# Graph network with relational, query-gated and attention layers on 256 nodes

A Trainium2 kernel in Tile, and a series of changes to it. Each change is traced through the code, then its result is given.

In the products with weights each fp32 operand is kept as a float32r high part and a low part, and such a product is three matmuls into PSUM for each `kc`. Weights stream through `prefetch`, which keeps two staged in `wst` tiles (two slots in `ws`), `feed`, which splits one into `wh`/`wl` (four slots each in `wp`), and `take`, which hands them out in order. `queries` projects the query embeddings into the DRAM tile `self.T`, and `rgcn` aggregates over relations. `gate` runs 96 turns in which `pump` advances the generators in `fill` and `settle` runs their deferred evacuations. Semaphores are generated from the recorded tile accesses; from `k.ordered = True` to `k.ordered = False` the instructions are also kept in program order, while outside that part ready work may be reordered.

## The inputs

The reference program's inputs, by name, type and shape:

~~~text
x: float32 [256, 768]
src: int32 [4352]
dst: int32 [4352]
edge_type_3: int32 [4352]
edge_type_4: int32 [4352]
L0_gnn_query_embs: float32 [8, 64, 768]
L0_gnn_W_rel1: float32 [3, 768, 768]
L0_gnn_W_root1: float32 [768, 768]
L0_gnn_b1: float32 [768]
L0_gnn_W_rel2: float32 [3, 768, 768]
L0_gnn_W_root2: float32 [768, 768]
L0_gnn_b2: float32 [768]
L0_gnn_Wg: float32 [768, 1536]
L0_gnn_bg: float32 [768]
L0_gnn_Wq: float32 [768, 1536]
L0_gnn_bq: float32 [768]
L1_gnn_W1: float32 [4, 768, 768]
L1_gnn_root1: float32 [768, 768]
L1_gnn_b1: float32 [768]
L1_gnn_W2: float32 [4, 768, 768]
L1_gnn_root2: float32 [768, 768]
L1_gnn_b2: float32 [768]
L1_gnn_W3: float32 [4, 768, 768]
L1_gnn_root3: float32 [768, 768]
L1_gnn_b3: float32 [768]
L2_gnn_W1: float32 [768, 256]
L2_gnn_a_src1: float32 [4, 64]
L2_gnn_a_dst1: float32 [4, 64]
L2_gnn_b1: float32 [256]
L2_gnn_W2: float32 [256, 256]
L2_gnn_a_src2: float32 [1, 256]
L2_gnn_a_dst2: float32 [1, 256]
L2_gnn_b2: float32 [256]
L2_gnn_Wm1: float32 [256, 256]
L2_gnn_bm1: float32 [256]
L2_gnn_Wm2: float32 [256, 768]
L2_gnn_bm2: float32 [768]
L3_gnn_W1: float32 [768, 768]
L3_gnn_a_src1: float32 [8, 96]
L3_gnn_a_dst1: float32 [8, 96]
L3_gnn_b1: float32 [768]
L3_gnn_W2: float32 [768, 768]
L3_gnn_a_src2: float32 [1, 768]
L3_gnn_a_dst2: float32 [1, 768]
L3_gnn_b2: float32 [768]
~~~

## The kernel

This version passes the check below. Parts that the changes do not touch are left out, as marked.

~~~python
from collections import deque
from contextlib import ExitStack
import numpy as np
import concourse.bass as bass
import concourse.tile as tile
from concourse import mybir
F32 = mybir.dt.float32
FR = mybir.dt.float32r
BF = mybir.dt.bfloat16
I32 = mybir.dt.int32
AF = mybir.ActivationFunctionType
OP = mybir.AluOpType
AX = mybir.AxisListType
N, D, E = 256, 768, 4352
KC = D // 128
NE = E // 128
CB = 384
BIASES = ["L0_gnn_b1", "L0_gnn_b2", "L0_gnn_bg", "L0_gnn_bq", "L1_gnn_b1", "L1_gnn_b2",
          "L1_gnn_b3", "L2_gnn_bm1", "L2_gnn_bm2"]
MARKS = []
GATE_LAG, GATE_HOLD = 3, 2
GATE_FILL, GATE_OUT, GATE_POOL = (8, 3.1, 1.7), 53, (0,)
def half(mh):
    return slice(mh * 128, mh * 128 + 128)
class Ordered:
    def __init__(self, net, engine):
        self.net, self.engine = net, engine
    def __getattr__(self, name):
        f = getattr(self.engine, name)
        def call(*a, **kw):
            r = f(*a, **kw)
            if self.net.ordered:
                self.net.tc.keep_in_program_order(r)
            return r
        return call
class Engines:
    def __init__(self, net, nc):
        for n in ("tensor", "vector", "scalar", "gpsimd", "sync"):
            setattr(self, n, Ordered(net, getattr(nc, n)))
class Net:
    def __init__(self, ctx, tc, d):
# ... lines 42 to 44 left out
        pool = lambda name, bufs, **kw: ctx.enter_context(tc.tile_pool(name=name, bufs=bufs, **kw))
# ... lines 46 to 54 left out
    def mark(self, name):
        MARKS.append((int(self.tc.nc.get_next_instruction_name().split('-')[1]), name))
    def psum(self):
        self.psv.close()
        self.pv = self.psv.enter_context(self.tc.tile_pool(name="psv", bufs=1, space=bass.MemoryType.PSUM))
    def pa(self):
        return self.pv.tile([128, 1024], F32, name="pA", bufs=3)
    def p1(self):
        return self.pv.tile([128, 512], F32, name="pS", bufs=6)
    def pb(self):
        return self.ps.tile([128, 512], F32, name="pB", bufs=2)
    def accs(self, mhs=(0, 1)):
        return {m: [self.p1()[:, :CB] for _ in range(2)] for m in mhs}
    def nat(self, tags=("nh", "nl")):
        return tuple(self.act.tile([128, 2, D], FR, name=n, tag=n) for n in tags)
    def split(self, hi, lo, src, relu=False, eng="av"):
        nc = self.nc
        hf = hi.bitcast(F32)
        if relu:
            nc.scalar.activation(hi, src, AF.Relu)
            nc.vector.scalar_tensor_tensor(lo, src, 0.0, hf, op0=OP.max, op1=OP.subtract)
            return
        if eng[0] == "a":
            nc.scalar.activation(hi, src, AF.Copy)
        else:
            nc.vector.tensor_copy(hi, src)
        (nc.vector if eng[1] == "v" else nc.gpsimd).tensor_tensor(lo, src, hf, OP.subtract)
    def constants(self):
        nc, d, c = self.nc, self.d, self.const
        st = self.act.tile([128, 2 * D], F32, name="h")
        self.ident = c.tile([128, 128], F32, name="ident")
        nc.scalar.dma_start(out=self.ident, in_=d["c_ident"])
        self.red = c.tile([128, 32], F32, name="red")
# ... lines 88 to 94 left out
        self.E = c.tile([96, 512], FR, name="E")
        nc.scalar.activation(self.E, st[:96, :512], AF.Copy)
        self.bsel = c.tile([48, 16], FR, name="bsel")
        nc.vector.tensor_copy(self.bsel, st[:48, 512:528])
        self.identr = c.tile([128, 128], FR, name="identr")
        nc.vector.tensor_copy(self.identr, self.ident)
        self.identb = c.tile([128, 128], BF, name="identb")
        nc.vector.tensor_copy(self.identb, self.ident)
        self.bh = c.tile([48, D], FR, name="bh")
        nc.vector.memset(self.bh.bitcast(F32), 0.0)
        self.split(self.bh[:16], self.bh[32:48], bs)
        self.ones = c.tile([128, 1], F32, name="ones")
        nc.vector.memset(self.ones, 1.0)
    def bias(self, out, name, c0, c1):
        i = BIASES.index(name)
        self.nc.tensor.matmul(out, self.bsel[:, i:i + 1].to_broadcast([48, 128]), self.bh[:, c0:c1],
                              start=True, stop=False)
    def bias_all(self, acc, name):
        for mh in acc:
            for cb in range(2):
                self.bias(acc[mh][cb], name, cb * CB, cb * CB + CB)
    def feed_parts(self, eng="av", parts=1):
        if not self.staged and not self.stream:
            return []
        todo = deque()
        self.fed.append((todo, {}))
        def step(i):
            def f():
                t = self.splitting(todo)
                a = t["a"]
                n = -(-a // parts)
                k = slice(i * n, min(i * n + n, a))
                if k.stop > k.start:
                    self.split(t["h"][:, k], t["l"][:, k], t["st"][:, k], eng=eng)
                if i == parts - 1:
                    self.prefetch()
            return f
        todo.extend(step(i) for i in range(parts))
        return [lambda: todo and todo.popleft()()] * parts
    def splitting(self, todo):
        t = next(t for q, t in self.fed if q is todo)
        if not t:
            self.prefetch()
            st, a, c = self.staged.popleft()
            h, l = (self.wp.tile([128, 2 * D], FR, name=n, tag=n)[:, :a * c].rearrange("p (a c) -> p a c", c=c)
                    for n in ("wh", "wl"))
            t.update(st=st, a=a, h=h, l=l)
        return t
    def feed(self, eng="av", parts=1):
        for f in self.feed_parts(eng, parts):
            f()
    def prefetch(self):
        while self.stream and len(self.staged) < 2:
            ap = self.stream.popleft()
            a, c = ap.shape[1], ap.shape[2]
            st = self.ws.tile([128, 2 * D], F32, name="wst", tag="wst")[:, :a * c].rearrange("p (a c) -> p a c", c=c)
            self.nc.sync.dma_start(out=st, in_=ap)
            self.staged.append((st, a, c))
    def take(self, n=1):
        out = []
        for _ in range(n):
            if not self.fed:
                self.feed()
            todo, t = self.fed[0]
            while todo:
                todo.popleft()()
            self.fed.popleft()
            out.append([(t["h"][:, j], t["l"][:, j]) for j in range(t["a"])])
        return out
# ... lines 164 to 180 left out
    def dense(self, *a, **kw):
        for _ in self.dense_gen(*a, **kw):
            pass
    def dense_gen(self, acc, th, tl, w, start, stop, mhs=(0, 1), cbs=(0, 1), cw=CB, feed=False):
        nc = self.nc
        for i, g in enumerate(w):
# ... lines 187 to 199 left out
    def tr_tiles(self, kcs=KC, tags=("th", "tl")):
        return tuple(self.act.tile([128, kcs, N], FR, name=n, tag=n) for n in tags)
    def transpose(self, t, nh, nl, kcs=KC, mhs=(0, 1), psum=None):
        nc = self.nc
        th, tl = t
        kg = min(3, kcs)
        for k in range(0, kcs, kg):
            for mh in mhs:
                p = (psum or self.pb)()[:, :kg * 128].rearrange("p (k m) -> p k m", m=128)
                for j in range(kg):
                    fs = half(k + j)
                    self.nc.tensor.matmul(p[:, j], nh[:, mh, fs], self.identr, start=True, stop=False)
                    self.nc.tensor.matmul(p[:, j], nl[:, mh, fs], self.identr, start=False, stop=True)
                self.split(th[:, k:k + kg, half(mh)], tl[:, k:k + kg, half(mh)], p)
        return t
    def evac(self, t, acc, mh):
        for cb in range(2):
            cs = slice(cb * CB, cb * CB + CB)
            self.split(t[0][:, mh, cs], t[1][:, mh, cs], acc[mh][cb], relu=True)
    def layernorm(self, x, out, mh, y):
        nc = self.nc
        nh, nl = out
        st = self.sm.tile([128, 2, 6], F32, name="ln_st")
        for i in range(2):
            nc.vector.bn_stats(st[:, i], x[:, mh, i * CB:i * CB + CB])
        mv = self.sm.tile([128, 2], F32, name="ln_mv")
        nc.vector.bn_aggr(mv, st)
        r = self.sm.tile([128, 3], F32, name="ln_r")
        v, z, t = (r[:, i:i + 1] for i in range(3))
        nc.vector.tensor_scalar(v, mv[:, 1:2], 1e-5, None, op0=OP.add)
        zi = z.bitcast(I32)
        nc.vector.tensor_scalar(zi, v.bitcast(I32), 1, None, op0=OP.arith_shift_right)
        nc.vector.tensor_scalar(zi, zi, -1.0, 1597463007.0, op0=OP.mult, op1=OP.add)
        for _ in range(4):
            nc.vector.scalar_tensor_tensor(t, z, v, z, op0=OP.mult, op1=OP.mult)
            nc.vector.tensor_scalar(t, t, -0.5, 1.5, op0=OP.mult, op1=OP.add)
            nc.vector.tensor_tensor(z, z, t, OP.mult)
        nc.vector.tensor_scalar(y, x[:, mh], mv[:, 0:1], z, op0=OP.subtract, op1=OP.mult)
        self.split(nh[:, mh], nl[:, mh], y, relu=True)
    def edges_load(self):
        nc, d = self.nc, self.d
        e = self.cp.tile([128, 4, NE], I32, name="e_i")
        for i, n in enumerate(("src", "dst", "edge_type_3", "edge_type_4")):
            nc.sync.dma_start(out=e[:, i], in_=d[n].rearrange("(p c) -> p c", c=NE))
        self.ef = self.cp.tile([128, 4, NE], F32, name="e_f")
        nc.vector.tensor_copy(self.ef, e)
        io_i = self.cp.tile([128, N], I32, name="io_i")
        nc.gpsimd.iota(io_i, pattern=[[1, N]], base=0, channel_multiplier=0)
        self.io = self.cp.tile([128, N], BF, name="io")
        nc.vector.tensor_copy(self.io, io_i)
    def edges(self):
        nc = self.nc
        f, io = self.ef, self.io
        w = self.cp.tile([128, 3, NE], F32, name="e_w")
        t = self.cp.tile([128, NE], F32, name="e_t")
# ... lines 255 to 258 left out
        ns = self.cp.tile([128, NE], F32, name="e_ns")
        nc.vector.tensor_scalar(ns, f[:, 0], -1.0, None, op0=OP.mult)
        V, B = [], []
        p = [self.pa() for _ in range(2)]
        for hf in range(2):
            c0, c1 = hf * NE // 2, (hf + 1) * NE // 2
            for c in range(c0, c1):
                os_ = self.cp.tile([128, N], BF, name="oh_s", bufs=2)
                od = self.cp.tile([128, 3, N], BF, name="oh_d", bufs=2)
                if c % 2:
                    ot = self.cp.tile([128, N], BF, name="oh_t", bufs=2)
# ... lines 270 to 280 left out
            v = pool.tile([128, 2, 3, N], F32, name=f"cv{hf}")
            b = pool.tile([128, 2, 3, N], F32, name=f"cb{hf}")
# ... lines 283 to 304 left out
        self.tot = self.ck.tile([128, 2, N], F32, name="tot")
        tmp = self.cp.tile([128, 2, N], F32, name="c_tmp")
# ... lines 307 to 309 left out
        c32 = self.ck.tile([128, 2, N], F32, name="c32")
# ... lines 311 to 314 left out
    def adj_tiles(self, R):
        return [self.aj.tile([128, 2, R, N], FR, name=n, tag=n) for n in ("ah", "al")]
    def adjacency(self, cs, tmp, per=None):
        nc = self.nc
        R = len(cs)
# ... lines 320 to 327 left out
        inv = self.sm.tile([128, 4 * R], F32, name="inv", bufs=1)
        nc.vector.tensor_scalar(inv[:, ::2], p[:, :4 * R:2], 1.0, None, op0=OP.max)
        nc.vector.reciprocal(inv[:, ::2], inv[:, ::2])
        for r, c in enumerate(cs):
# ... lines 332 to 335 left out
            a = tmp.tile([128, 2, N], F32, name="an")
            nc.vector.tensor_tensor(a, c, p[:, None, :].to_broadcast([128, 2, N]), OP.mult)
            if per is None:
                self.split(ah[:, :, r], al[:, :, r], a)
            else:
                h = tmp.tile([128, 2, N], FR, name="ahr", bufs=2)
                l = tmp.tile([128, 2, N], FR, name="alr", bufs=2)
                self.split(h, l, a)
                per(r, h, l)
        if per is None:
            return ah, al
    def counts_late(self):
        nc = self.nc
        self.a4 = [self.dram.tile([128, 2, 4, N], F32, name=f"a4{i}") for i in range(2)]
        def put(r, ah, al):
            nc.sync.dma_start(out=self.a4[0][:, :, r], in_=ah.bitcast(F32))
            nc.sync.dma_start(out=self.a4[1][:, :, r], in_=al.bitcast(F32))
        self.adjacency(self.c4, self.lt, per=put)
        self.cnt = self.const.tile([128, 2, N], F32, name="cnt")
# ... lines 355 to 359 left out
        nc.scalar.activation(self.cnt, p.rearrange("p (a b) -> p a b", b=N), AF.Copy)
    def adj4(self):
        t = self.adj_tiles(4)
        for a, src in zip(t, self.a4):
            self.nc.gpsimd.dma_start(out=a, in_=src.bitcast(FR))
        return t
    def aggregate(self, nh, nl, adj, Y, R):
        nc = self.nc
        ah, al = adj
        Yh, Yl = Y
        RN = R * N
        for k in range(KC):
            fs = half(k)
            for b0 in range(0, RN, 512):
                b1 = min(b0 + 512, RN)
                o = self.p1()[:, :b1 - b0]
                for sh in range(2):
                    hs = ah[:, sh].rearrange("p r n -> p (r n)")[:, b0:b1]
                    ls = al[:, sh].rearrange("p r n -> p (r n)")[:, b0:b1]
                    nc.tensor.matmul(o, nh[:, sh, fs], hs, start=sh == 0, stop=False)
                    nc.tensor.matmul(o, nh[:, sh, fs], ls, start=False, stop=False)
                    nc.tensor.matmul(o, nl[:, sh, fs], hs, start=False, stop=sh == 1)
                self.split(Yh[:, k, b0:b1], Yl[:, k, b0:b1], o)
    def rgcn(self, x, bias, adj, R, early=(0,), fill=None, tr=("th", "tl"), prev=None):
        Y = (self.yp.tile([128, KC, R * N], FR, name="Yh"), self.yp.tile([128, KC, R * N], FR, name="Yl"))
        t = self.tr_tiles(tags=tr)
        if prev:
            self.join(t, x, *prev)
        else:
            self.transpose(t, *x, mhs=early)
        acc = self.accs(early)
        self.bias_all(acc, bias)
        late = tuple(m for m in (0, 1) if m not in early)
        w = self.take(3)
        self.dense(acc, *t, w, False, False, mhs=early, feed=not late)
        self.aggregate(*x, adj, Y, R)
        if late:
            self.transpose(t, *x, mhs=late)
            a2 = self.accs(late)
            self.bias_all(a2, bias)
            acc.update(a2)
            self.dense(acc, *t, w, False, False, mhs=late, feed=True)
        for r in range(R):
            y = [a[:, :, r * N:(r + 1) * N] for a in Y]
            w = self.take(3)
            if r < R - 1:
                self.dense(acc, *y, w, False, False, feed=True)
            if fill:
                fill(r)
        self.dense(acc, *y, w, False, True, mhs=(0,))
        return acc, self.dense_gen(acc, *y, w, False, True, mhs=(1,))
    def join(self, t, x, acc, rest, feeds=3):
        self.evac(x, acc, 0)
        for _ in range(2):
            next(rest)
        self.transpose(t, *x, mhs=(0,))
        for i in range(3):
            if i < feeds:
                self.feed(self.eng)
            for _ in range(2):
                next(rest, None)
        self.evac(x, acc, 1)
    def queries(self):
        nc, d = self.nc, self.d
        self.T = self.dram.tile([8, 96, 4 * D], F32, name="T_scr")
        qh = self.qp.tile([128, KC, 512], FR, name="qh")
        ql = self.qp.tile([128, KC, 512], FR, name="ql")
        for k in range(0, KC, 2):
            s = self.ws.tile([128, 2 * D], F32, name="wst", tag="wst")[:, :1024].rearrange("p (a c) -> p a c", c=512)
            nc.sync.dma_start(out=s, in_=d["qT"][:, k:k + 2])
            self.split(qh[:, k:k + 2], ql[:, k:k + 2], s, eng="ap")
        for cb in range(3):
            w, = self.take()
            gh = self.qp.tile([128, 8, 4, 32], FR, name="gh", bufs=2)
            gl = self.qp.tile([128, 8, 4, 32], FR, name="gl", bufs=2)
            for t in range(4):
                ts = half(t)
                p = self.pb()[:, :256]
                self.bias(p, "L0_gnn_bg", cb * 256, cb * 256 + 256)
                for kc in range(KC):
                    h, l = w[kc]
                    nc.tensor.matmul(p, qh[:, kc, ts], h, start=False, stop=False)
                    nc.tensor.matmul(p, qh[:, kc, ts], l, start=False, stop=False)
                    nc.tensor.matmul(p, ql[:, kc, ts], h, start=False, stop=kc == KC - 1)
                self.split(gh[:, :, t], gl[:, :, t], p.rearrange("p (a b) -> p a b", b=32))
            for i, g in enumerate((gh, gl)):
                nc.sync.dma_start(out=self.T[:, 64 + i * 16:80 + i * 16, cb * 1024:(cb + 1) * 1024],
                                  in_=g.rearrange("p a t f -> p (a t f)").bitcast(F32))
            self.feed(self.eng)
    def product(self, p, th, tl, mh, w, start):
        nc = self.nc
        for kc in range(KC):
            h, l = w[kc]
            for n, (x, y) in enumerate(((th, h), (th, l), (tl, h))):
                nc.tensor.matmul(p, x[:, kc, half(mh)], y, start=start and kc == 0 and n == 0, stop=kc == KC - 1 and n == 2)
                if kc < KC - 1 or n < 2:
                    yield
    def gate_hg(self, mh, t, w, gp, T, done):
        nc = self.nc
        for c in range(3):
            p = self.pb()[:, :256]
            yield from self.product(p, *t, mh, w[c], True)
            def evac(c=c, p=p):
                hc = gp.tile([128, 256], F32, name="hc", bufs=2)
# ... lines 464 to 466 left out
                if b0 in T:
                    for a in (0, 4):
                        o = [T[b0][i * 32:i * 32 + 32, c * 1024 + a * 128:c * 1024 + (a + 4) * 128].rearrange(
                            "p (a t f) -> p a t f", t=4, f=32) for i in range(2)]
                        self.split(o[0], o[1], v[:32, a:a + 4].to_broadcast([32, 4, 4, 32]))
                    b0 += 1
                v = v.to_broadcast([128, 8, 4, 32])
                if c % 2:
                    g = [self.act.tile([128, 8, 4, 32], FR, name=n, tag=n) for n in ("nh", "nl")]
                else:
                    g = gp.tile([128, 2, 8, 4, 32], FR, name="g", tag="g")
                    g = [g[:, 0], g[:, 1]]
                self.split(g[0], g[1], v, eng="vp")
                for i in range(2):
                    nc.sync.dma_start(out=self.T[b0:mh * 4 + 4, i * 32:i * 32 + 32, c * 1024:(c + 1) * 1024],
                                      in_=g[i][b0 % 4 * 32:].rearrange("p a t f -> p (a t f)").bitcast(F32))
                if mh == 1:
                    done()
            yield evac
    def gate_top(self, at, t, done):
        nc = self.nc
        for c in range(3):
            w, = self.take()
            cs = slice(c * 256, c * 256 + 256)
            for mh in range(2):
                p = self.pb()[:, :256]
                self.bias(p, "L0_gnn_bq", cs.start, cs.stop)
                yield from self.product(p, *t, mh, w, False)
                def evac(p=p, mh=mh, cs=cs):
                    nc.scalar.activation(at[:, mh, cs], p, AF.Copy)
                    if mh == 1:
                        done()
                yield evac
    def gate_out(self, mh, h, at, q, w, gp, outs, resid, psum, done=None):
        nc = self.nc
        ms = half(mh)
        ts = []
        for c in range(4):
            if c < 3:
                p = psum()
                for i in range(2):
                    k = 2 * c + i
                    nc.tensor.matmul(p[:, half(i)], q[0][:, k, ms], self.identr, start=True, stop=False)
                    nc.tensor.matmul(p[:, half(i)], q[1][:, k, ms], self.identr, start=False, stop=True)
                def evac(p=p, c=c):
                    t = gp.tile([128, 256], F32, name="g_t", bufs=2)
                    nc.scalar.activation(t, p[:, :256], AF.Tanh)
                    nc.gpsimd.tensor_tensor(t, t, h[:, mh, c * 256:c * 256 + 256], OP.subtract)
                    ts.append(t)
                yield evac
            if c > 0:
                acc = psum()[:, :256]
                yield from self.product(acc, *q, mh, w[c - 1], True)
                def evac(c=c - 1, acc=acc):
                    cs = slice(c * 256, c * 256 + 256)
                    a = gp.tile([128, 256], F32, name="g_a", bufs=2)
                    nc.vector.tensor_tensor(a, acc, at[:, mh, cs], OP.add)
                    nc.scalar.activation(a, a, AF.Sigmoid)
                    nc.vector.tensor_tensor(a, a, ts[c], OP.mult)
                    nc.vector.tensor_tensor(a, a, h[:, mh, cs], OP.add)
                    if resid is None:
                        self.split(outs[0][:, mh, cs], outs[1][:, mh, cs], a)
                    else:
                        nc.vector.tensor_tensor(resid[:, mh, cs], resid[:, mh, cs], a, OP.add)
                    if done:
                        done(c)
                yield evac
    def gate(self, prev, gp, resid=None, half_done=None):
        nc, d = self.nc, self.d
        acc, rest = prev
        fill, deferred, pieces = [], [], deque()
        T, Q, P, qi, qt, wq, outs = {}, {}, {}, {}, [], [], []
        clock = [0]
        def pump(n):
            while n > 0 and fill:
                e = next(fill[0], self)
                if e is self:
                    fill.pop(0)
                    continue
                n -= 1
                if e:
                    deferred.append(e)
                    break
            return n
        def settle():
            while deferred:
                deferred.pop(0)()
        def load(b, r0=0):
            T[b] = gp.tile([96, 4 * D], FR, name="T", bufs=2)
            nc.gpsimd.dma_start(out=T[b][r0:], in_=self.T[b, r0:].bitcast(FR))
            Q[b] = gp.tile([128, 24, 16], F32, name="Q", bufs=2)
            nc.sync.dma_start(out=Q[b], in_=d["qP"][b])
        def more():
            pieces.extend((clock[0] + GATE_LAG, f) for f in self.feed_parts("vp", 3))
        def reduce(g, l):
            b, cg, lh = g // 4, g // 2 % 2, g % 2
            if g % 4 == 0 and l == 0:
                qi[b] = self.pb()
            Pv = P[g].rearrange("p (c j) l n -> p c j l n", j=4)
            for j in range(4):
                o = qi[b][j * 32:j * 32 + 32, :384].rearrange("p (c l n) -> p c l n", l=2, n=32)[:, cg * 3:cg * 3 + 3]
                nc.tensor.matmul(o, self.red, Pv[:, :, j, l:l + 2], start=g % 4 == 0 and l == 0,
                                 stop=g % 4 == 3 and l == 6, tile_position=(0, j * 32), skip_group_check=True)
            if g % 4 == 3 and l == 6:
                def evac():
                    if not qt:
                        qt.extend(self.tr_tiles(tags=("nh", "nl")))
                    qv = qi[b][:, :384].rearrange("p (c l n) -> p c l n", l=2, n=32)
                    q2 = self.sm.tile([128, KC, 32], F32, name="q2", bufs=2)
                    nc.scalar.activation(q2, qv[:, :, 0], AF.Copy)
                    nc.vector.tensor_tensor(q2, q2, qv[:, :, 1], OP.add)
                    ns = slice(b * 32, b * 32 + 32)
                    self.split(qt[0][:, :, ns], qt[1][:, :, ns], q2)
                deferred.append(evac)
        warm = self.sm.tile([128, 1], F32, name="warm", bufs=1)
        nc.scalar.activation(warm, self.ones, AF.Sigmoid)
        load(0, 64)
        x = self.nat()
        t = self.tr_tiles()
        self.join(t, x, acc, rest, 2)
        h = self.act.tile([128, 2, D], F32, name="h")
        at = gp.tile([128, 2, D], F32, name="at")
# ... lines 589 to 591 left out
        wg = self.take(3)
        fill += [self.gate_hg(0, t, wg, gp, T, None), self.gate_hg(1, t, wg, gp, {}, more), self.gate_top(at, t, more)]
        more()
        pump(18)
        settle()
        self.transpose(t, *x, mhs=(1,), psum=self.p1)
        pump(18)
        self.psum()
        todo, due, hold = [], 0., 0
        for i in range(96):
            clock[0] = i
            g, s = i // 3, i % 3
            b, cg, lh = g // 4, g // 2 % 2, g % 2
            if s == 0:
                P[g] = gp.tile([128, 12, 8, 32], F32, name="P", tag="P", bufs=3)
            p = self.pa()
            for j in range(4):
                fb = cg * 12 + s * 4 + j
                nc.tensor.matmul(p[:, j * 256:j * 256 + 256], T[b][:, half(fb)],
                                 self.E[:, lh * 256:lh * 256 + 256], start=True, stop=True)
            settle()
            o = P[g][:, s * 4:s * 4 + 4]
            f0 = cg * 12 + s * 4
            qa = Q[b][:, f0:f0 + 4, lh * 8:lh * 8 + 8][:, :, :, None].to_broadcast([128, 4, 8, 32])
            if s in GATE_POOL:
                nc.scalar.activation(o.rearrange("p a l n -> p (a l n)"), p, AF.Sigmoid)
                nc.gpsimd.tensor_tensor(o, o, qa, OP.mult)
            else:
                nc.scalar.activation(p, p, AF.Sigmoid)
                nc.vector.tensor_tensor(o, p.rearrange("p (a l n) -> p a l n", a=4, n=32), qa, OP.mult)
            if i == 5 or i % 12 == 1 and 0 < b < 7:
                load(b + 1)
            if pieces and pieces[0][0] <= i:
                pieces.popleft()[1]()
            if s == 2:
                todo += [(g, l) for l in (0, 2, 4, 6)]
            n = 2
            while todo and (n and i >= 3 * todo[0][0] + 2 + GATE_LAG and i >= hold):
                g2, l2 = todo.pop(0)
                reduce(g2, l2)
                n -= 1
                if g2 % 4 == 3 and l2 == 6:
                    hold = i + GATE_HOLD
            if i == GATE_OUT:
                if resid is None:
                    outs.extend(self.nat(("th", "tl")))
                wq += self.take(3)
                fill.append(self.gate_out(0, h, at, qt, wq, gp, outs, resid, self.pb))
            due = min(due + (GATE_FILL[0] if i < 5 else GATE_FILL[1] if i < GATE_OUT else GATE_FILL[2]), 9)
            if due >= 1 and i < 95:
                n = int(due)
                due -= n - pump(n)
        settle()
        for a in todo:
            reduce(*a)
        settle()
        while fill:
            pump(10 ** 6)
            settle()
        self.psum()
        if half_done:
            half_done(h[:, 0])
        fill.append(self.gate_out(1, h, at, qt, wq, gp, outs, resid, self.p1, lambda c: self.feed(self.eng)))
        last = []
        while fill:
            pump(10 ** 6)
            for f in last:
                f()
            last, deferred[:] = deferred[:], []
        for f in last:
            f()
        self.h = h
        return outs
    def att_vec(self, ap, asrc, adst, H, tmp):
        nc = self.nc
        kcs, cols = ap.shape[1], ap.shape[2]
        C = cols // H
        ab = tmp.tile([128, 2, cols], F32, name="att_b", tag="att_b")
        for i, a in enumerate((asrc, adst)):
            nc.gpsimd.dma_start(out=ab[:, i], in_=a.rearrange("h c -> (h c)")[None, :].to_broadcast([128, cols]))
        wa = tmp.tile([128, kcs, 2 * H], F32, name="att_w", tag="att_w")
        yield
        for k in range(kcs):
            if k % 2 == 0:
                s = tmp.tile([128, 2, cols], F32, name="att_s", tag="att_s")
                nc.gpsimd.dma_start(out=s, in_=ap[:, k:k + 2])
                yield
            ts = []
            for i in range(2):
                t = tmp.tile([128, cols], F32, name="att_t", tag="att_t", bufs=2)
                nc.gpsimd.tensor_tensor(t, s[:, k % 2], ab[:, i], OP.mult)
                ts.append(t)
            yield
            for i in range(2):
                nc.vector.tensor_reduce(wa[:, k, i * H:(i + 1) * H], ts[i].rearrange("p (h c) -> p h c", c=C),
                                        AX.X, OP.add)
        i = len(self.wa)
        h = self.const.tile([128, kcs, 2 * H], FR, name=f"wah{i}")
        l = self.const.tile([128, kcs, 2 * H], FR, name=f"wal{i}")
        self.split(h, l, wa)
        self.wa.append((h, l))
    def bcast(self, ap, pool, name):
        t = pool.tile([128, ap.shape[0]], F32, name=name)
        self.nc.sync.dma_start(out=t, in_=ap[None, :].to_broadcast([128, ap.shape[0]]))
        return t
    def gat(self, t, w, wa, cols, H, cnt, neg, pool, emit):
        nc = self.nc
        C = cols // H
        th, tl = t
        w = [g for a in w for g in a]
        kcs = len(w)
        ats = self.sm.tile([128, 2, 2 * H], F32, name="ats", bufs=1)
        ad2 = self.sm.tile([128, 2, H], F32, name="ad2", bufs=1)
        p = self.pb()
        for mh in range(2):
            o = p[:, mh * 2 * H:(mh + 1) * 2 * H]
            for kc in range(kcs):
                for n, (x, y) in enumerate(((th, wa[0]), (th, wa[1]), (tl, wa[0]))):
                    nc.tensor.matmul(o, x[:, kc, half(mh)], y[:, kc], start=kc == 0 and n == 0,
                                     stop=kc == kcs - 1 and n == 2)
        nc.vector.tensor_copy(ats, p[:, :4 * H].rearrange("p (m h) -> p m h", m=2))
        nc.vector.tensor_scalar(ad2, ats[:, :, H:], 0.2, None, op0=OP.mult)
        C2 = C + 2
        hh = pool.tile([128, 2, H, C2], FR, name="hh", tag="hh")
        hl = pool.tile([128, 2, H, C2], FR, name="hl", tag="hl")
# ... lines 717 to 721 left out
        def project(c0, mh):
            p = self.pb()[:, :cw]
            for kc in range(kcs):
                for n, (x, y) in enumerate(((th, w[kc][0]), (th, w[kc][1]), (tl, w[kc][0]))):
                    nc.tensor.matmul(p, x[:, kc, half(mh)], y[:, c0:c0 + cw], start=kc == 0 and n == 0,
                                     stop=kc == kcs - 1 and n == 2)
            if H > 1:
                hs = slice(c0 // C, (c0 + cw) // C)
                self.split(hh[:, mh, hs, :C], hl[:, mh, hs, :C], p.rearrange("p (h c) -> p h c", c=C))
            else:
                self.split(hh[:, mh, 0, c0:c0 + cw], hl[:, mh, 0, c0:c0 + cw], p)
        Ph = pool.tile([128, H, 2, N], FR, name="Ph", tag="Ph")
        Pl = pool.tile([128, H, 2, N], FR, name="Pl", tag="Pl")
        hp = min(H, 2)
        def weights(h0):
            ab = [self.p1().rearrange("p (h s) -> p h s", s=N)[:, :hp] for _ in range(2)]
            es = []
            for dh in range(2):
# ... lines 740 to 746 left out
                m = self.sm.tile([128, 4, hp], F32, name="g_m", bufs=3)
# ... lines 748 to 751 left out
                e = pool.tile([128, hp, N], F32, name="g_e", tag="g_e", bufs=4)
                q = pool.tile([128, hp, N], F32, name="g_q", tag="g_q", bufs=2)
# ... lines 754 to 762 left out
        def turn(h0, es):
            for h in range(hp):
                pt = self.pb().rearrange("p (s d) -> p s d", d=N)
                for dh in range(2):
                    for sh in range(2):
                        nc.tensor.transpose(pt[:, sh, half(dh)], es[dh][:, h, half(sh)], self.ident)
                self.split(Ph[:, h0 + h], Pl[:, h0 + h], pt)
# ... lines 770 to 794 left out
        rzs = [self.sm.tile([128, H], F32, name="g_rz") for _ in range(2)]
# ... lines 796 to 808 left out
    def mask(self, cnt, pool):
        t = pool.tile([128, 2, N], BF, name="neg")
        self.nc.vector.tensor_scalar(t, cnt, 0.0, -1e30, op0=OP.is_equal, op1=OP.mult)
        return t
    def residual(self, X, acc):
        for mh in range(2):
            for cb in range(2):
                x = X[:, mh, cb * CB:cb * CB + CB]
                self.nc.vector.tensor_tensor(x, acc[mh][cb], x, OP.add)
    def layer2(self, X):
        nc, d, tc = self.nc, self.d, self.tc
        with tc.tile_pool(name="l2", bufs=1) as pool:
            b1, b2 = self.bcast(d["L2_gnn_b1"], pool, "b1"), self.bcast(d["L2_gnn_b2"], pool, "b2")
            cnt = pool.tile([128, 2, N], F32, name="cnt2")
# ... lines 823 to 828 left out
            h = self.act.tile([128, 2, D], F32, name="h")
# ... lines 830 to 832 left out
            for i, (n, H, b) in enumerate((("L2_gnn_W1", 4, b1), ("L2_gnn_W2", 1, b2))):
                x = self.nat()
                def emit(dh, c0, p, rz):
                    hs, cc = p.shape[1], p.shape[2]
                    s = slice(c0, c0 + hs * cc)
                    r = pool.tile([128, hs, cc], F32, name="g_r", tag="g_r", bufs=2)
                    rf = r.rearrange("p h c -> p (h c)")
                    if H == 1:
                        nc.vector.scalar_tensor_tensor(rf, p[:, 0], rz, b[:, s], op0=OP.mult, op1=OP.add)
                    else:
                        nc.vector.tensor_tensor(r, p, rz[:, :, None].to_broadcast([128, hs, cc]), OP.mult)
                        nc.vector.tensor_tensor(rf, rf, b[:, s], OP.add)
                    self.split(x[0][:, dh, s], x[1][:, dh, s], rf, relu=True)
# ... lines 846 to 859 left out
    def layer3(self, X):
        nc, d, tc = self.nc, self.d, self.tc
        out = d["out"]
        with tc.tile_pool(name="l3", bufs=1) as pool:
# ... lines 864 to 866 left out
            h = self.act.tile([128, 2, D], F32, name="h")
# ... lines 868 to 871 left out
            def emit1(dh, c0, p, rz):
                hs, cc = p.shape[1], p.shape[2]
                s = slice(c0, c0 + hs * cc)
                r, m, e = (pool.tile([128, hs, cc], F32, name=f"g_r{i}", tag=f"g_r{i}", bufs=2)[:] for i in range(3))
# ... lines 876 to 884 left out
            self.gat(t, self.take(3), self.wa[2], D, 8, self.cnt, neg, pool, emit1)
            t = self.transpose(self.tr_tiles(), *x)
            def emit2(dh, c0, p, rz):
                s = slice(c0, c0 + p.shape[2])
                r = pool.tile([128, p.shape[2]], F32, name="g_o", tag="g_o", bufs=2)
                nc.vector.scalar_tensor_tensor(r, p[:, 0], rz, b2[:, s], op0=OP.mult, op1=OP.add)
                nc.vector.tensor_tensor(r, r, X[:, dh, s], OP.add)
                nc.sync.dma_start(out=out[half(dh), s], in_=r)
            self.gat(t, self.take(3), self.wa[3], D, 1, self.cnt, neg, pool, emit2)
    def out(self, t):
        self.nc.sync.dma_start(out=self.d["out"].rearrange("(m p) f -> p m f", p=128), in_=t)
    def relu(self, prev):
        for _ in prev[1]:
            pass
        h = self.act.tile([128, 2, D], F32, name="h")
        for mh in range(2):
            for cb in range(2):
                self.nc.scalar.activation(h[:, mh, cb * CB:cb * CB + CB], prev[0][mh][cb], AF.Relu)
        return h
def body(tc, d, upto=99):
    MARKS.clear()
    with ExitStack() as ctx:
# ... lines 907 to 910 left out
        k.plan()
        k.eng = "ap"
        k.aj = ctx.enter_context(tc.tile_pool(name="aj", bufs=1))
        ck = ExitStack()
        k.ck = ck.enter_context(tc.tile_pool(name="ck", bufs=1, side="right"))
        X = k.act.tile([128, 2, D], F32, name="X")
        with ExitStack() as s:
            k.qp = s.enter_context(tc.tile_pool(name="qp", bufs=1, side="right"))
            with tc.tile_pool(name="cp", bufs=1, side="right") as k.cp:
# ... lines 920 to 924 left out
            for mh in range(2):
                nc.sync.dma_start(out=X[:, mh], in_=d["x"][half(mh)])
            x = k.nat()
            h = k.act.tile([128, 2, D], F32, name="h")
            for mh in range(2):
                k.layernorm(X, x, mh, h[:, mh])
            k.mark("qg")
            k.queries()
        k.mark("adj3")
        A3 = k.adjacency(k.c3, k.ck)
        k.mark("rg1")
        with tc.tile_pool(name="yp", bufs=1) as k.yp, tc.tile_pool(name="lt", bufs=1) as k.lt:
            k.psum()
            prev = k.rgcn(x, "L0_gnn_b1", A3, 3, early=(0, 1), fill=lambda r: k.counts_late() if r == 0 else None)
        k.ordered = True
        k.eng = "av"
        ck.close()
        if upto == 1:
            return k.out(k.relu(prev))
        k.mark("gate1")
        with tc.tile_pool(name="gp", bufs=1) as gp:
            x = k.gate(prev, gp)
        if upto == 2:
            return k.out(x[0].bitcast(F32))
        k.mark("rg2")
        with tc.tile_pool(name="yp", bufs=1) as k.yp:
            prev = k.rgcn(x, "L0_gnn_b2", A3, 3, tr=("nh", "nl"))
        adj4 = k.adj4()
        if upto == 3:
            return k.out(k.relu(prev))
        k.mark("gate2")
        with tc.tile_pool(name="gp", bufs=1) as gp:
            def half_done(y):
                x.extend(k.nat(("th", "tl")))
                k.layernorm(X, x, 0, y)
            x = []
            k.gate(prev, gp, X, half_done)
        if upto == 4:
            return k.out(X)
        with tc.tile_pool(name="y4", bufs=1) as k.yp:
            k.mark("L1_1")
            k.layernorm(X, x, 1, k.h[:, 1])
            atts = [("L2_gnn_W1", "L2_gnn_a_src1", "L2_gnn_a_dst1", 4), ("L2_gnn_W2", "L2_gnn_a_src2", "L2_gnn_a_dst2", 1),
                    ("L3_gnn_W1", "L3_gnn_a_src1", "L3_gnn_a_dst1", 8), ("L3_gnn_W2", "L3_gnn_a_src2", "L3_gnn_a_dst2", 1)]
            def att():
                for w, s, t, H in atts:
                    yield from k.att_vec(d[w], d[s], d[t], H, k.yp)
            steps = att()
            prev = None
            for i in (1, 2, 3):
                k.mark(f"L1_{i}")
                if prev:
                    x = k.nat(("th", "tl"))
                prev = k.rgcn(x, f"L1_gnn_b{i}", adj4, 4, tr=("nh", "nl"), prev=prev)
            k.ordered = False
            for _ in steps:
                pass
            for _ in prev[1]:
                pass
            k.residual(X, prev[0])
        if upto == 5:
            return k.out(X)
# ... lines 987 to 992 left out
def kmaj(w):
    w = np.asarray(w)
    return np.ascontiguousarray(w.reshape(w.shape[:-2] + (w.shape[-2] // 128, 128, w.shape[-1])).swapaxes(-3, -2))
def layouts(x):
    o = {}
    for n, a in x.items():
        a = np.asarray(a)
        if n in ("L0_gnn_Wg", "L0_gnn_Wq"):
            o[n + "_t"] = kmaj(a[:, :D].T)
            o[n + "_b"] = kmaj(a[:, D:].T)
        elif n == "L0_gnn_query_embs":
            qt = a.reshape(8, 4, 16, D).transpose(1, 0, 2, 3).reshape(512, D)
            o["qT"] = np.ascontiguousarray(qt.T.reshape(KC, 128, 512).swapaxes(0, 1))
            o["qP"] = np.ascontiguousarray(a.reshape(8, 4, 16, 24, 32).transpose(0, 1, 4, 3, 2).reshape(8, 128, 24, 16))
        elif a.ndim >= 2 and n not in ("x",) and "_a_" not in n:
            o[n] = kmaj(a)
        else:
            o[n] = np.ascontiguousarray(a)
    sel = np.zeros((96, 16, 32), np.float32)
# ... lines 1012 to 1019 left out
    o["c_red"] = np.ascontiguousarray(np.tile(np.eye(32, dtype=np.float32), (4, 1)))
    return o
def build(arrs, upto=99):
    import concourse.bacc as bacc
    nc = bacc.Bacc("TRN2", target_bir_lowering=False, num_devices=1)
    d, m = {}, {}
    for n, a in arrs.items():
        m[f"in_{n}_dram"] = a
        d[n] = nc.dram_tensor(f"in_{n}_dram", a.shape, mybir.dt.from_np(a.dtype), kind="ExternalInput").ap()
    d["out"] = nc.dram_tensor("out_0_dram", (N, D), F32, kind="ExternalOutput").ap()
    with tile.TileContext(nc) as tc:
        body(tc, d, upto)
    return nc, m
def kernel(**inputs):
    from concourse.bass_utils import run_bass_kernel_spmd as run
    nc, m = build(layouts(inputs))
    r = run(nc, [m], core_ids=[0])
    return r.results[0]["out_0_dram"]
~~~

## The check

Each version is built for the chip and then run in the instruction-level simulator with its race detector on. The run must end, and the outputs must be finite and agree with the reference within bounds. A version can fail by a data race (a PSUM bank conflict among them), a semaphore race, a deadlock, NaN or inf, wrong values, a read of memory that it has not written, or a refusal by the build. The simulator fills memory that was never written with NaN and refuses most reads of bytes that still belong to an earlier tile. Tile gives a tile its slot at its first write; tiles of one tag take their slots in the order in which the code first writes them, while other ready work may be reordered; a deadlock over slots is found when the kernel is built.

## Change 1, to the kernel above

~~~diff
--- before.py
+++ after.py
@@ -18,8 +18,8 @@
 BIASES = ["L0_gnn_b1", "L0_gnn_b2", "L0_gnn_bg", "L0_gnn_bq", "L1_gnn_b1", "L1_gnn_b2",
           "L1_gnn_b3", "L2_gnn_bm1", "L2_gnn_bm2"]
 MARKS = []
-GATE_LAG, GATE_HOLD = 3, 2
-GATE_FILL, GATE_OUT, GATE_POOL = (8, 3.1, 1.7), 53, (0,)
+GATE_LAG, GATE_HOLD = 3, 3
+GATE_FILL, GATE_OUT, GATE_POOL = (8, 3.5, 1.7), 53, (0,)
 def half(mh):
     return slice(mh * 128, mh * 128 + 128)
 class Ordered:
@@ -380,12 +380,13 @@
                     nc.tensor.matmul(o, nh[:, sh, fs], ls, start=False, stop=False)
                     nc.tensor.matmul(o, nl[:, sh, fs], hs, start=False, stop=sh == 1)
                 self.split(Yh[:, k, b0:b1], Yl[:, k, b0:b1], o)
-    def rgcn(self, x, bias, adj, R, early=(0,), fill=None, tr=("th", "tl"), prev=None):
+    def rgcn(self, x, bias, adj, R, early=(0,), fill=None, tr=("th", "tl"), prev=None, t=None):
         Y = (self.yp.tile([128, KC, R * N], FR, name="Yh"), self.yp.tile([128, KC, R * N], FR, name="Yl"))
-        t = self.tr_tiles(tags=tr)
+        ready = t
+        t = t or self.tr_tiles(tags=tr)
         if prev:
             self.join(t, x, *prev)
-        else:
+        elif not ready:
             self.transpose(t, *x, mhs=early)
         acc = self.accs(early)
         self.bias_all(acc, bias)
@@ -597,7 +598,7 @@
         self.transpose(t, *x, mhs=(1,), psum=self.p1)
         pump(18)
         self.psum()
-        todo, due, hold = [], 0., 0
+        todo, due, hold, rest = [], 0., 0, 0
         for i in range(96):
             clock[0] = i
             g, s = i // 3, i % 3
@@ -621,7 +622,7 @@
                 nc.vector.tensor_tensor(o, p.rearrange("p (a l n) -> p a l n", a=4, n=32), qa, OP.mult)
             if i == 5 or i % 12 == 1 and 0 < b < 7:
                 load(b + 1)
-            if pieces and pieces[0][0] <= i:
+            if s == 1 and pieces and pieces[0][0] <= i:
                 pieces.popleft()[1]()
             if s == 2:
                 todo += [(g, l) for l in (0, 2, 4, 6)]
@@ -638,9 +639,11 @@
                 wq += self.take(3)
                 fill.append(self.gate_out(0, h, at, qt, wq, gp, outs, resid, self.pb))
             due = min(due + (GATE_FILL[0] if i < 5 else GATE_FILL[1] if i < GATE_OUT else GATE_FILL[2]), 9)
-            if due >= 1 and i < 95:
+            if due >= 1 and i < 95 and i >= rest:
                 n = int(due)
                 due -= n - pump(n)
+                if deferred:
+                    rest = i + 2
         settle()
         for a in todo:
             reduce(*a)
@@ -651,17 +654,21 @@
         self.psum()
         if half_done:
             half_done(h[:, 0])
-        fill.append(self.gate_out(1, h, at, qt, wq, gp, outs, resid, self.p1, lambda c: self.feed(self.eng)))
-        last = []
+        fill.append(self.gate_out(1, h, at, qt, wq, gp, outs, resid, self.p1))
         while fill:
             pump(10 ** 6)
-            for f in last:
-                f()
-            last, deferred[:] = deferred[:], []
-        for f in last:
-            f()
+            if len(deferred) > 1 + (not fill):
+                deferred.pop(0)()
+        while len(deferred) > 1:
+            deferred.pop(0)()
         self.h = h
-        return outs
+        x = outs or self.x
+        t = self.tr_tiles(tags=("nh", "nl"))
+        self.transpose(t, *x, mhs=(0,))
+        settle()
+        for _ in range(3):
+            self.feed(self.eng)
+        return x, t
     def att_vec(self, ap, asrc, adst, H, tmp):
         nc = self.nc
         kcs, cols = ap.shape[1], ap.shape[2]
@@ -943,22 +950,21 @@
             return k.out(k.relu(prev))
         k.mark("gate1")
         with tc.tile_pool(name="gp", bufs=1) as gp:
-            x = k.gate(prev, gp)
+            x, t = k.gate(prev, gp)
         if upto == 2:
             return k.out(x[0].bitcast(F32))
         k.mark("rg2")
         with tc.tile_pool(name="yp", bufs=1) as k.yp:
-            prev = k.rgcn(x, "L0_gnn_b2", A3, 3, tr=("nh", "nl"))
+            prev = k.rgcn(x, "L0_gnn_b2", A3, 3, t=t)
         adj4 = k.adj4()
         if upto == 3:
             return k.out(k.relu(prev))
         k.mark("gate2")
         with tc.tile_pool(name="gp", bufs=1) as gp:
             def half_done(y):
-                x.extend(k.nat(("th", "tl")))
-                k.layernorm(X, x, 0, y)
-            x = []
-            k.gate(prev, gp, X, half_done)
+                k.x = k.nat(("th", "tl"))
+                k.layernorm(X, k.x, 0, y)
+            x, t = k.gate(prev, gp, X, half_done)
         if upto == 4:
             return k.out(X)
         with tc.tile_pool(name="y4", bufs=1) as k.yp:
@@ -975,7 +981,7 @@
                 k.mark(f"L1_{i}")
                 if prev:
                     x = k.nat(("th", "tl"))
-                prev = k.rgcn(x, f"L1_gnn_b{i}", adj4, 4, tr=("nh", "nl"), prev=prev)
+                prev = k.rgcn(x, f"L1_gnn_b{i}", adj4, 4, tr=("nh", "nl"), prev=prev, t=t if i == 1 else None)
             k.ordered = False
             for _ in steps:
                 pass
~~~

The change re-paces the fill and pieces in `gate`, and moves the next layer's first-half transpose and three `feed` calls to its end, passing `t` to `rgcn`. Two things are to be checked: whether each `nh`/`nl` tile of `gate_hg`, `qt` and the closing transpose is first written after its predecessor's last read, and whether `gate_top` makes all its `take` calls before `wq` does.

In `gate_hg`, `if c % 2:` gives `nh`/`nl` to `c` 1 only. For `mh` 0 that evacuation is settled in turn 0, after `self.transpose(t, *x, mhs=(1,), psum=self.p1)` has read `x`. A product with its evacuation is 18 yields, and `pump` stops at each evacuation. With budgets 8 and 3.5 and `rest = i + 2`, `mh` 1, `c` 1 ends in turn 12 and is settled in turn 13. `qt` is first written in turn 16, because group 3's last `reduce` falls in turn 15. The closing transpose follows every `gate_out` matmul on `qt`; the one evacuation still deferred reads `acc`, `at`, `ts`, `h` and, in the second gate, `resid`, but not `qt`. Each tile follows its predecessor's last read.

The same count puts the three `take` calls of `gate_top` in turns 19, 31 and 41, and its last evacuation in turn 50. `wq` takes at `GATE_OUT`, turn 53. Seven `more` calls make 21 pieces, at most one per `s == 1` turn; the last runs in turn 64, so the three closing `feed` calls pop later weights. The order of weights holds.

Verdict: it passes the check.

Result: the version passed the check.

## Change 2, on top of change 1

~~~diff
--- before.py
+++ after.py
@@ -425,10 +425,14 @@
         self.T = self.dram.tile([8, 96, 4 * D], F32, name="T_scr")
         qh = self.qp.tile([128, KC, 512], FR, name="qh")
         ql = self.qp.tile([128, KC, 512], FR, name="ql")
+        for _ in range(4):
+            self.feed(self.eng)
         for k in range(0, KC, 2):
             s = self.ws.tile([128, 2 * D], F32, name="wst", tag="wst")[:, :1024].rearrange("p (a c) -> p a c", c=512)
             nc.sync.dma_start(out=s, in_=d["qT"][:, k:k + 2])
             self.split(qh[:, k:k + 2], ql[:, k:k + 2], s, eng="ap")
+        for _ in range(4):
+            self.feed(self.eng)
         for cb in range(3):
             w, = self.take()
             gh = self.qp.tile([128, 8, 4, 32], FR, name="gh", bufs=2)
@@ -477,7 +481,7 @@
                 else:
                     g = gp.tile([128, 2, 8, 4, 32], FR, name="g", tag="g")
                     g = [g[:, 0], g[:, 1]]
-                self.split(g[0], g[1], v, eng="vp")
+                self.split(g[0], g[1], v, eng="vv" if mh else "vp")
                 for i in range(2):
                     nc.sync.dma_start(out=self.T[b0:mh * 4 + 4, i * 32:i * 32 + 32, c * 1024:(c + 1) * 1024],
                                       in_=g[i][b0 % 4 * 32:].rearrange("p a t f -> p (a t f)").bitcast(F32))
~~~

The change adds four `feed` calls before and four after the `qT` loads in `queries`, and moves the low-part subtraction of `gate_hg` for `mh` 1 to the vector engine. Two things are to be checked: whether every `wst` tile, staged weights and `s` alike, can get a slot in first-write order, and whether every `wh`/`wl` split finds a slot whose readers do not wait on it.

Each `feed` splits the oldest staged weight into `wh`/`wl`, and `prefetch` refills `staged` to two. After the four feeds above the `qT` loop, weights one to four hold the four `wh` slots, and weights five and six hold both `wst` slots. The first `s` is written after them, so it waits until weight five is split.

That split belongs to the first feed below the loop and needs a `wh` slot. Weights one to three are read by the `cb` products with `qh` and `ql`, which are made from `s`. Only bias matmuls can run there: they open two `pB` tiles, and the third finds both slots held. Weight four is read in `rgcn`, whose `transpose` needs a `pB` tile behind that third one.

So `s` waits for the split, the split for a reader, and every reader for `s`; reordering cannot open this. Eight weights ahead would also overrun four slots in the ordered part, but `queries` stands earlier in the program.

Verdict: it deadlocks.

Result: the version deadlocked.

~~~text
DeadlockException: Deadlock detected!
Tile pB_727 (needed by I-728, InstMatmult from kernel.py::31) is waiting for a slot of tag 'pB' (without tag= or offset=, a tile's tag is its name) of pool 'ps' (bufs=2); all of that tag's slots are held by pB_683, pB_705.
Tile wh_657 (needed by I-659, InstActivation from kernel.py::31) is waiting for a slot of tag 'wh' (without tag= or offset=, a tile's tag is its name) of pool 'wp' (bufs=4); all of that tag's slots are held by wh_621, wh_627, wh_633, wh_639.
Tile wst_645 (needed by I-646, InstDMACopy from kernel.py::31) is waiting for a slot of tag 'wst' (without tag= or offset=, a tile's tag is its name) of pool 'ws' (bufs=2); all of that tag's slots are held by wst_637, wst_643.
If the tiles on a line above must be live at the same time, raise bufs= for their tag or give some of them another tag.
[cut]
~~~

## Change 3, on top of change 1

~~~diff
--- before.py
+++ after.py
@@ -18,8 +18,8 @@
 BIASES = ["L0_gnn_b1", "L0_gnn_b2", "L0_gnn_bg", "L0_gnn_bq", "L1_gnn_b1", "L1_gnn_b2",
           "L1_gnn_b3", "L2_gnn_bm1", "L2_gnn_bm2"]
 MARKS = []
-GATE_LAG, GATE_HOLD = 3, 3
-GATE_FILL, GATE_OUT, GATE_POOL = (8, 3.5, 1.7), 53, (0,)
+GATE_LAG, GATE_HOLD = 3, 2
+GATE_FILL, GATE_OUT, GATE_POOL = (8, 3.1, 1.7), 53, (0,)
 def half(mh):
     return slice(mh * 128, mh * 128 + 128)
 class Ordered:
@@ -429,6 +429,8 @@
             s = self.ws.tile([128, 2 * D], F32, name="wst", tag="wst")[:, :1024].rearrange("p (a c) -> p a c", c=512)
             nc.sync.dma_start(out=s, in_=d["qT"][:, k:k + 2])
             self.split(qh[:, k:k + 2], ql[:, k:k + 2], s, eng="ap")
+        for _ in range(4):
+            self.feed(self.eng)
         for cb in range(3):
             w, = self.take()
             gh = self.qp.tile([128, 8, 4, 32], FR, name="gh", bufs=2)
@@ -477,7 +479,7 @@
                 else:
                     g = gp.tile([128, 2, 8, 4, 32], FR, name="g", tag="g")
                     g = [g[:, 0], g[:, 1]]
-                self.split(g[0], g[1], v, eng="vp")
+                self.split(g[0], g[1], v, eng="vv" if mh else "vp")
                 for i in range(2):
                     nc.sync.dma_start(out=self.T[b0:mh * 4 + 4, i * 32:i * 32 + 32, c * 1024:(c + 1) * 1024],
                                       in_=g[i][b0 % 4 * 32:].rearrange("p a t f -> p (a t f)").bitcast(F32))
~~~

The change restores the earlier `GATE_HOLD` and `GATE_FILL`, adds four `feed` calls after the `qT` loads, and puts the `mh` 1 subtraction of `gate_hg` on the vector engine. Two things are to be checked: whether `gate_hg` first writes its last `nh`/`nl` tiles before `qt` takes those tags, and whether the `wh`/`wl` slots hold all weights fed ahead once program order is kept.

Only `c` 1 of `gate_hg` uses `nh`/`nl`, and a product with its evacuation is 18 yields. The `mh` 0 generator reaches its last evacuation in turn 2, so `rest` is 4. Turn 4 gives nine yields, the cap on `due`. At 3.1 per turn `mh` 1 then ends `c` 0 in turn 7 and `c` 1 in turn 13; `settle` writes those tiles in turn 14. Group 3's `reduce` calls are due from turn 14, two per turn, so the evacuation that first writes `qt` is deferred in turn 15 and runs in turn 16. The tags pass in order.

The new feeds follow the `qT` loads, so each `s` precedes the weights they stage. Every `cb` takes one weight and feeds one, leaving four ahead. The last `rgcn` round takes three without feeding, leaving one: four slots. `join` feeds two, each after two `next(rest)` calls, and `wg` takes those three. Each later `more` follows both halves' products on a weight. In turn 53 `wq` holds three beside `gate_top`'s last weight. The closing feeds follow the last `gate_out` product on those three. Four slots suffice.

Verdict: it passes the check.

Result: the version passed the check.

## Change 4, on top of change 1

~~~diff
--- before.py
+++ after.py
@@ -429,6 +429,8 @@
             s = self.ws.tile([128, 2 * D], F32, name="wst", tag="wst")[:, :1024].rearrange("p (a c) -> p a c", c=512)
             nc.sync.dma_start(out=s, in_=d["qT"][:, k:k + 2])
             self.split(qh[:, k:k + 2], ql[:, k:k + 2], s, eng="ap")
+        for _ in range(4):
+            self.feed(self.eng)
         for cb in range(3):
             w, = self.take()
             gh = self.qp.tile([128, 8, 4, 32], FR, name="gh", bufs=2)
@@ -477,7 +479,7 @@
                 else:
                     g = gp.tile([128, 2, 8, 4, 32], FR, name="g", tag="g")
                     g = [g[:, 0], g[:, 1]]
-                self.split(g[0], g[1], v, eng="vp")
+                self.split(g[0], g[1], v, eng="vv" if mh else "vp")
                 for i in range(2):
                     nc.sync.dma_start(out=self.T[b0:mh * 4 + 4, i * 32:i * 32 + 32, c * 1024:(c + 1) * 1024],
                                       in_=g[i][b0 % 4 * 32:].rearrange("p a t f -> p (a t f)").bitcast(F32))
~~~

The change adds four `feed` calls between the `qT` loads and the `cb` loop of `queries`, and puts the low-part subtraction of `gate_hg` for `mh` 1 on the vector engine. Two things are to be checked: whether `g[0]` and `g[1]` are complete before their DMAs into `self.T`, and whether each later `wh`/`wl` split has a slot freed by reads earlier in program order.

With `eng="vv"`, `split` runs `nc.vector.tensor_copy(hi, src)` and then a vector `tensor_tensor` that reads `hf`, the same bytes. The Trainium skill's page "VectorE: DVE Perf Modes" says that the drain does not make such a same-engine read safe; the order comes from the semaphore generated for the recorded write and read. Each `nc.sync.dma_start` into `self.T` comes after the split and depends on the writer of `g[i]` in the same way. `load(4)`, the first load of those rows, comes in turn 37, after the last `gate_hg` evacuation in turn 18. Both parts are complete when they leave.

The four feeds come after every `s`, and each `cb` feeds one weight after its own matmuls, so four stay ahead. The last `rgcn` round takes three and leaves one. `join` feeds two, each behind two `next(rest)` calls, and `wg` takes three. The first `more` claims the fourth slot; later ones sit in evacuations behind both halves' products. The closing feeds follow the last `gate_out` product, which frees three slots beside one weight ahead. Every split has its slot.

Verdict: it passes the check.

Result: the version passed the check.

## Change 5, to the kernel above

~~~diff
--- before.py
+++ after.py
@@ -424,6 +424,8 @@
         self.T = self.dram.tile([8, 96, 4 * D], F32, name="T_scr")
         qh = self.qp.tile([128, KC, 512], FR, name="qh")
         ql = self.qp.tile([128, KC, 512], FR, name="ql")
+        for _ in range(4):
+            self.feed(self.eng)
         for k in range(0, KC, 2):
             s = self.ws.tile([128, 2 * D], F32, name="wst", tag="wst")[:, :1024].rearrange("p (a c) -> p a c", c=512)
             nc.sync.dma_start(out=s, in_=d["qT"][:, k:k + 2])
@@ -476,7 +478,7 @@
                 else:
                     g = gp.tile([128, 2, 8, 4, 32], FR, name="g", tag="g")
                     g = [g[:, 0], g[:, 1]]
-                self.split(g[0], g[1], v, eng="vp")
+                self.split(g[0], g[1], v, eng="vv" if mh else "vp")
                 for i in range(2):
                     nc.sync.dma_start(out=self.T[b0:mh * 4 + 4, i * 32:i * 32 + 32, c * 1024:(c + 1) * 1024],
                                       in_=g[i][b0 % 4 * 32:].rearrange("p a t f -> p (a t f)").bitcast(F32))
~~~

The change adds four `feed` calls before the `qT` loads in `queries`, and moves the low-part subtraction of `gate_hg` for `mh` 1 from the gpsimd to the vector engine. Two things are to be checked: whether the `wh`/`wl` slots suffice for the weights fed ahead through the ordered part, and whether the `qT` tiles `s` can get `wst` slots behind the weights that `prefetch` stages.

`queries` takes three weights and feeds three beyond its first four, so four are ahead at its end. The last `rgcn` round takes three and feeds none, leaving one; `join` adds two, and `wg` takes all three. In `gate` the first `more` claims the fourth slot, and each later one sits in an evacuation behind both halves' products. Four slots cover the ordered part.

At the `qT` loop, the new feeds have put weights one to four in the four `wh` slots, and `prefetch` has staged weights five and six in both `wst` slots. The first `s` is written after them and needs weight five split. That split, at the end of `cb` 0, needs a `wh` slot. Weights one to three are read by products with `qh` and `ql`, made from `s`. Their bias matmuls open two `pB` tiles, and the third waits. Weight four is read in `rgcn`, whose `transpose` needs a `pB` tile behind it. `s` waits for the split, the split for a reader, and each reader for `s`; the circle is closed.

Verdict: it deadlocks.

Result: the version deadlocked.

~~~text
DeadlockException: Deadlock detected!
Tile pB_703 (needed by I-704, InstMatmult from kernel.py::31) is waiting for a slot of tag 'pB' (without tag= or offset=, a tile's tag is its name) of pool 'ps' (bufs=2); all of that tag's slots are held by pB_659, pB_681.
Tile wh_749 (needed by I-751, InstActivation from kernel.py::31) is waiting for a slot of tag 'wh' (without tag= or offset=, a tile's tag is its name) of pool 'wp' (bufs=4); all of that tag's slots are held by wh_621, wh_627, wh_633, wh_639.
Tile wst_645 (needed by I-646, InstDMACopy from kernel.py::31) is waiting for a slot of tag 'wst' (without tag= or offset=, a tile's tag is its name) of pool 'ws' (bufs=2); all of that tag's slots are held by wst_637, wst_643.
If the tiles on a line above must be live at the same time, raise bufs= for their tag or give some of them another tag.
[cut]
~~~
